# A change to a kernel

A Trainium2 kernel in Tile for eight cores. Each change is traced through the code before it is run; then its result is given, and at the end why.

## The inputs

From the reference program:

~~~python
kernel_name = 'mk_adaln_ffn_d2_seqx_r4_9e93fd'
~~~

The reference program's inputs, by name, type and shape, before any split over the cores:

~~~text
x: bfloat16 [32, 64, 1024]
cond_128: bfloat16 [32, 128]
fside_S_0: bfloat16 [64]
L0_cond_W0: bfloat16 [128, 128]
L0_cond_b0: bfloat16 [128]
L0_cond_W1: bfloat16 [128, 128]
L0_cond_b1: bfloat16 [128]
L0_cond_W2: bfloat16 [128, 8]
L0_cond_b2: bfloat16 [8]
L0_cond_weight: bfloat16 [8, 64, 64, 1]
L0_cond_bias_k: bfloat16 [8, 64]
L0_ffn_gate: bfloat16 [8, 16]
L0_ffn_kernel: bfloat16 [1024, 1024]
L0_ffn_bias: bfloat16 [1024]
L0_ffn_lora_A: bfloat16 [16, 32, 1024]
L0_ffn_lora_B: bfloat16 [16, 1024, 32]
L0_ffn_lora_A_shared: bfloat16 [32, 1024]
L0_ffn_lora_B_shared: bfloat16 [1024, 32]
L1_cond_weight: bfloat16 [64, 16, 9]
L1_cond_c_weight: bfloat16 [64, 128]
L1_ffn_w12: bfloat16 [2048, 1024]
L1_ffn_b12: bfloat16 [2048]
L1_ffn_w3: bfloat16 [1024, 1024]
L1_ffn_b3: bfloat16 [1024]
~~~

## The kernel

This version passes the check below.

~~~python
import concourse.bass as bass
import concourse.tile as tile
from concourse import mybir
BF = mybir.dt.bfloat16
F32 = mybir.dt.float32
AF = mybir.ActivationFunctionType
ALU = mybir.AluOpType
AX = mybir.AxisListType
GROUPS = [list(range(8))]
ALL = ("core_a", "core_b", "hbm")
from concourse.libnrt import (
    PhysicalAddress,
    get_dma_mask_from_physical,
    logical_to_physical_core_id,
)
ENG = mybir.EngineType
def input_shard_spec():
    return {
        "x": (ALL, None, None),
        "cond_128": (ALL, None),
        "L0_ffn_lora_A": (None, None, ALL),
        "L0_ffn_lora_B": (None, ALL, None),
        "L1_ffn_w12": (ALL, None),
        "L1_ffn_w3": (ALL, None),
    }
def kernel(tc, ins, outs):
    nc = tc.nc
    out = outs[0][:, :, :]
    ins = {k: v[tuple(slice(None) for _ in v.shape)] for k, v in ins.items()}
    with (
        tc.sbuf_pool(name="const", bufs=1) as cp,
        tc.sbuf_pool(name="work", bufs=3) as wp,
        tc.psum_pool(name="ptr", bufs=2) as ptr,
        tc.psum_pool(name="psm", bufs=2) as psm,
        tc.psum_pool(name="pmm", bufs=4) as pmm,
    ):
        abr = cp.tile([128, 8, 64], BF, name="abr")
        W12T = [cp.tile([128, 8, 8, 128], BF, name=f"W12T{a}") for a in range(2)]
        W3T = cp.tile([128, 8, 8, 128], BF, name="W3T")
        gat = [cp.tile([128, 8, 1024], BF, name="gat0"),
               cp.tile([128, 8, 512], BF, name="gat1"), cp.tile([128, 8, 512], BF, name="gat2")]
        with (
            tc.collective(replica_groups=GROUPS,
                          shared_outs=[abr[:], W12T[0][:], W12T[1][:], W3T[:]] + [g[:] for g in gat],
                          sems=7) as cc,
            tc.manual_schedule(engines={ENG.PE, ENG.DVE, ENG.Activation, ENG.Pool, ENG.SP}),
        ):
            _body(tc, nc, ins, out, cc, cp, wp, ptr, psm, pmm, abr, W12T, W3T, gat)
def _body(tc, nc, ins, out, cc, cp, wp, ptr, psm, pmm, abr, W12T, W3T, gat):
    V, S, G, T, SP = nc.vector, nc.scalar, nc.gpsimd, nc.tensor, nc.sync
    condT = cp.tile([128, 4], BF, name="condT")
    SP.dma_start(out=condT[:], in_=ins["cond_128"].rearrange("b d -> d b"), allow_slow_non_contiguous=True)
    W0 = cp.tile([128, 128], BF, name="W0")
    SP.dma_start(out=W0[:], in_=ins["L0_cond_W0"])
    w12n = cp.tile([128, 2, 1024], BF, name="w12n")
    SP.dma_start(out=w12n[:], in_=ins["L1_ffn_w12"].rearrange("(a p) l -> p a l", a=2))
    w3n = cp.tile([128, 1024], BF, name="w3n")
    SP.dma_start(out=w3n[:], in_=ins["L1_ffn_w3"])
    xs = cp.tile([128, 2, 1024], BF, name="xs")
    SP.dma_start(out=xs[:], in_=ins["x"].flatten_outer_dims().rearrange("(p q) h -> q p h", p=2))
    ker = cp.tile([128, 8, 1024], BF, name="ker")
    kv = ins["L0_ffn_kernel"].rearrange("(c p) n -> p c n", p=128)
    for c in range(0, 8, 2):
        SP.dma_start(out=ker[:, c:c + 2, :], in_=kv[:, c:c + 2, :])
    b12r = cp.tile([16, 128], BF, name="b12r")
    SP.dma_start(out=b12r[:], in_=ins["L1_ffn_b12"].rearrange("(t p) -> t p", p=128))
    b3b = cp.tile([128, 1024], BF, name="b3b")
    SP.dma_start(out=b3b[:], in_=ins["L1_ffn_b3"].rearrange("(u n) -> u n", u=1).broadcast_to([128, 1024]))
    dummy = cp.tile([1, 8], F32, name="dummy")
    V.memset(dummy[:], 0.0)
    b01 = cp.tile([128, 2], BF, name="b01")
    S.dma_start(out=b01[:, 0:1], in_=ins["L0_cond_b0"].rearrange("(p u) -> p u", u=1))
    W1 = cp.tile([128, 128], BF, name="W1")
    S.dma_start(out=W1[:], in_=ins["L0_cond_W1"])
    S.activation(dummy[:], dummy[:], AF.Erf)
    W2 = cp.tile([128, 8], BF, name="W2")
    S.dma_start(out=W2[:], in_=ins["L0_cond_W2"])
    Wl = cp.tile([128, 4, 64], BF, name="Wl")
    S.dma_start(out=Wl[:], in_=ins["L0_cond_weight"].rearrange("k o i u -> (k o) (i u)").rearrange("(c p) i -> p c i", p=128))
    G.dma_start(out=b01[:, 1:2], in_=ins["L0_cond_b1"].rearrange("(p u) -> p u", u=1))
    b2 = cp.tile([1, 8], BF, name="b2")
    G.dma_start(out=b2[:], in_=ins["L0_cond_b2"].rearrange("(u k) -> u k", u=1))
    gatb = cp.tile([128, 128], BF, name="gatb")
    G.dma_start(out=gatb[:], in_=ins["L0_ffn_gate"].rearrange("g n -> (g n)").rearrange("(u n) -> u n", u=1).broadcast_to([128, 128]))
    ident = cp.tile([128, 128], BF, name="ident")
    G.memset(ident[:], 0.0)
    G.affine_select(out=ident[:], in_=ident[:], compare_op=ALU.not_equal, fill=1.0,
                    base=0, pattern=[[-1, 128]], channel_multiplier=1)
    lA = cp.tile([128, 4, 128], BF, name="lA")
    G.dma_start(out=lA[:], in_=ins["L0_ffn_lora_A"].rearrange("n r h -> (n r) h").rearrange("(c p) h -> p c h", p=128))
    lB = cp.tile([128, 16, 32], BF, name="lB")
    G.dma_start(out=lB[:], in_=ins["L0_ffn_lora_B"].rearrange("n o r -> o n r"))
    bkc = cp.tile([128, 4], BF, name="bkc")
    G.dma_start(out=bkc[:], in_=ins["L0_cond_bias_k"].rearrange("k o -> (k o)").rearrange("(c p) -> p c", p=128), allow_slow_non_contiguous=True)
    BD = cp.tile([128, 2, 128], BF, name="BD")
    G.memset(BD[:], 0.0)
    lAs = cp.tile([32, 1024], BF, name="lAs")
    G.dma_start(out=lAs[:], in_=ins["L0_ffn_lora_A_shared"])
    lBs = cp.tile([128, 8, 32], BF, name="lBs")
    G.dma_start(out=lBs[:], in_=ins["L0_ffn_lora_B_shared"].rearrange("(j p) r -> p j r", j=8))
    cw = cp.tile([64, 16, 9], BF, name="cw")
    G.dma_start(out=cw[:], in_=ins["L1_cond_weight"])
    mask = cp.tile([64, 4], F32, name="mask")
    G.memset(mask[:], 1.0)
    G.affine_select(out=mask[:], in_=mask[:], compare_op=ALU.is_ge, fill=0.0, base=0,
                    pattern=[[-16, 4]], channel_multiplier=1)
    G.affine_select(out=mask[:], in_=mask[:], compare_op=ALU.is_ge, fill=0.0, base=15,
                    pattern=[[16, 4]], channel_multiplier=-1)
    E = cp.tile([64, 11, 64], BF, name="E")
    G.memset(E[:], 0.0)
    X2 = cp.tile([128, 4, 516], BF, name="X2")
    G.memset(X2[:, :, 0:2], 0.0)
    G.memset(X2[:, :, 514:516], 0.0)
    ones1 = cp.tile([1, 128], BF, name="ones1")
    V.memset(ones1[:], 1.0)
    AxT = cp.tile([65, 256], BF, name="AxT")
    V.memset(AxT[64:65, :], 1.0)
    ident2 = cp.tile([128, 64], BF, name="ident2")
    idr = cp.tile([128, 32], BF, name="idr")
    b01s = cp.tile([128, 2], F32, name="b01s")
    b01f = cp.tile([128, 2], F32, name="b01f")
    def gelu(Wt, rhs, j):
        V.tensor_scalar_mul(b01s[:, j:j + 1], b01[:, j:j + 1], 0.7071067811865476)
        V.tensor_copy(b01f[:, j:j + 1], b01[:, j:j + 1])
        ps = psm.tile([128, 4], F32, name="mlp", tag="sm")
        T.matmul(ps[:], Wt[:], rhs, start=True, stop=True)
        e = cp.tile([128, 4], F32, name=f"erf{j}")
        S.activation(e[:], ps[:], AF.Erf, bias=b01s[:, j:j + 1], scale=0.7071067811865476)
        u = cp.tile([128, 4], F32, name=f"gu{j}")
        V.tensor_scalar(u[:], ps[:], b01f[:, j:j + 1], 0.5, op0=ALU.add, op1=ALU.mult)
        h = cp.tile([128, 4], BF, name=f"gh{j}")
        V.scalar_tensor_tensor(h[:], e[:], 1.0, u[:], op0=ALU.add, op1=ALU.mult)
        return h
    h1 = gelu(W0, condT[:], 0)
    V.tensor_copy(ident2[0:64, :], ident[0:64, 0:64])
    V.tensor_copy(ident2[64:128, :], ident[64:128, 64:128])
    h2 = gelu(W1, h1[:], 1)
    pl = psm.tile([4, 8], F32, name="logit", tag="sm")
    T.matmul(pl[:], ones1[:, 0:4], b2[:], start=True, stop=False)
    T.matmul(pl[:], h2[:], W2[:], start=False, stop=True)
    w12o = [cp.tile([128, 8, 128], BF, name=f"w12o{a}") for a in range(2)]
    def w12_transposes(a):
        pt = ptr.tile([128, 8, 128], BF, name="ptw", tag="tr")
        for lc in range(8):
            tt, s = lc // 2, lc % 2
            T.transpose(pt[:, lc, :], w12n[:, a, tt * 256 + s:tt * 256 + s + 255:2], ident[:])
        return pt
    mx = cp.tile([4, 1], F32, name="mx")
    V.reduce_max(mx[:], pl[:], axis=AX.X)
    nmx = cp.tile([4, 1], F32, name="nmx")
    V.tensor_scalar_mul(nmx[:], mx[:], -1.0)
    sp = cp.tile([4, 8], F32, name="sp")
    sn = cp.tile([4, 8], F32, name="sn")
    S.activation(sn[:], pl[:], AF.Sigmoid, bias=mx[:], scale=-1.0)
    S.activation(sp[:], pl[:], AF.Sigmoid, bias=nmx[:], scale=1.0)
    V.reciprocal(sn[:], sn[:])
    ex = cp.tile([4, 8], F32, name="ex")
    sm = cp.tile([4, 1], F32, name="smx")
    V.scalar_tensor_tensor(ex[:], sp[:], 1.0, sn[:], op0=ALU.mult, op1=ALU.mult, accum_out=sm[:])
    V.reciprocal(sm[:], sm[:])
    att = cp.tile([4, 8], BF, name="att")
    V.tensor_scalar_mul(att[:], ex[:], sm[:])
    attx = cp.tile([4, 8, 64], BF, name="attx")
    V.tensor_copy(attx[:], att[:].unsqueeze(2).broadcast_to([4, 8, 64]))
    pt0 = w12_transposes(0)
    S.copy(w12o[0][:], pt0[:])
    patt = psm.tile([128, 4, 4], F32, name="patt", tag="sm")
    for c in range(4):
        T.matmul(patt[:, c, :], attx[:, 2 * c:2 * c + 2, :], ident[0:4, 0:4], start=True, stop=True)
    pt1 = w12_transposes(1)
    S.copy(w12o[1][:], pt1[:])
    attb = cp.tile([128, 4, 4], BF, name="attb")
    V.tensor_copy(attb[:], patt[:])
    D = cp.tile([128, 4, 4, 64], BF, name="D")
    Wd2 = cp.tile([128, 4, 2, 64], BF, name="Wd2")
    G.tensor_copy(Wd2[:, :, 0, :], Wl[:])
    G.tensor_copy(Wd2[:, :, 1, :], Wl[:])
    bkx = cp.tile([128, 4, 128], BF, name="bkx")
    G.tensor_copy(bkx[:], bkc[:].unsqueeze(2).broadcast_to([128, 4, 128]))
    for c in range(4):
        V.tensor_tensor(D[:, c], ident2[:].unsqueeze(1).broadcast_to([128, 4, 64]),
                        attb[:, c].unsqueeze(2).broadcast_to([128, 4, 64]), op=ALU.mult)
    pag = psm.tile([128, 4, 64], F32, name="pag", tag="sm")
    for c in range(4):
        T.matmul(pag[:], Wd2[:, c], D[:, c], start=(c == 0), stop=(c == 3))
    pab = psm.tile([128, 256], F32, name="pab", tag="sm")
    for c in range(4):
        T.matmul(pab[:], bkx[:, c], D[:, c], start=(c == 0), stop=(c == 3))
    V.tensor_copy(BD[0:64, :, 0:64], pag[0:64].rearrange("i (p b) o -> i p b o", b=2)[:, :, 0, :])
    S.copy(BD[64:128, :, 64:128], pag[64:128].rearrange("i (p b) o -> i p b o", b=2)[:, :, 1, :])
    aggb = cp.tile([128, 256], F32, name="aggb")
    S.copy(aggb[:], pab[:])
    gsel = cp.tile([128, 4, 8], BF, name="gsel")
    gv = gatb[:].rearrange("p (g c n) -> p n c g", g=8, c=4)
    for n in range(4):
        V.tensor_copy(idr[n * 32:(n + 1) * 32, :], ident[n * 32:(n + 1) * 32, n * 32:(n + 1) * 32])
        V.tensor_copy(gsel[n * 32:(n + 1) * 32], gv[n * 32:(n + 1) * 32, n])
    G8 = cp.tile([128, 4, 8, 32], BF, name="G8")
    V.tensor_tensor(G8[:], idr[:].unsqueeze(1).unsqueeze(1).broadcast_to([128, 4, 8, 32]),
                    gsel[:].unsqueeze(3).broadcast_to([128, 4, 8, 32]), op=ALU.mult)
    plb = ptr.tile([128, 4, 128], BF, name="plb", tag="tr")
    for c in range(4):
        T.transpose(plb[:, c, :], lB[:, 4 * c:4 * c + 4, :], ident[:])
    lBT = cp.tile([128, 4, 128], BF, name="lBT")
    S.copy(lBT[:], plb[:])
    pab8 = pmm.tile([128, 2, 8, 32], F32, name="pab8", tag="mm")
    for c in range(4):
        T.matmul(pab8[:, 0], lA[:, c, :], G8[:, c], start=(c == 0), stop=(c == 3))
    for c in range(4):
        T.matmul(pab8[:, 1], lBT[:, c, :], G8[:, c], start=(c == 0), stop=(c == 3))
    abo = cp.tile([128, 8, 64], BF, name="abo")
    S.copy(abo[:].rearrange("p g (u r) -> p u g r", u=2), pab8[:])
    sems = cc.sems
    inc = cc.remote_dma_broadcast_einops(abr[:], abo[:], remote_sem=sems[0], rearrange="R p S f -> S p R f")
    cc.wait_inc(sems[0], inc, acquire=[abr[:]])
    def bcast(dst, src, sem):
        inc = cc.remote_dma_broadcast_einops(dst[:].rearrange("p r c m -> p r (c m)"), src[:].rearrange("p c m -> p (c m)"),
                                             remote_sem=sem, repeat="R p f -> S p R f")
        cc.wait_inc(sem, inc, acquire=[dst[:]])
    for a in range(2):
        bcast(W12T[a], w12o[a], sems[1 + a])
    ccw = cp.tile([64, 128], BF, name="ccw")
    G.dma_start(out=ccw[:], in_=ins["L1_cond_c_weight"])
    fsr = cp.tile([1, 64], BF, name="fsr")
    G.dma_start(out=fsr[:], in_=ins["fside_S_0"].rearrange("(u o) -> u o", u=1))
    BT = cp.tile([65, 1024], BF, name="BT")
    G.dma_start(out=BT[64:65, :], in_=ins["L0_ffn_bias"].rearrange("(u n) -> u n", u=1))
    for g in range(4):
        G.tensor_scalar(E[:, 1:10, g * 16:(g + 1) * 16], cw[:].rearrange("o i k -> o k i"), mask[:, g:g + 1], None,
                        op0=ALU.mult)
    o0T = cp.tile([128, 8, 256], BF, name="o0T")
    for p in range(2):
        for hh in range(2):
            ps = pmm.tile([128, 4, 128], F32, name="po0", tag="mm")
            for j in range(4):
                ht = hh * 4 + j
                T.matmul(ps[:, j, :], xs[:, p, ht * 128:(ht + 1) * 128], BD[:, p, :], start=True, stop=True)
            V.tensor_tensor(o0T[:, hh * 4:hh * 4 + 4, p * 128:(p + 1) * 128], ps[:],
                            aggb[:, p * 128:(p + 1) * 128].unsqueeze(1).broadcast_to([128, 4, 128]), op=ALU.add)
    w3o = cp.tile([128, 8, 128], BF, name="w3o")
    pt = ptr.tile([128, 8, 128], BF, name="ptw3", tag="tr")
    for c in range(8):
        T.transpose(pt[:, c, :], w3n[:, c * 128:(c + 1) * 128], ident[:])
    S.copy(w3o[:], pt[:])
    bcast(W3T, w3o, sems[3])
    x1 = cp.tile([128, 2, 1024], BF, name="x1")
    xr = cp.tile([128, 2, 1024], BF, name="xr")
    cT = cp.tile([128, 4, 2, 256], BF, name="cT")
    def ffn0_main(p):
        pss = [pmm.tile([128, 512], F32, name=f"pf0_{nh}", tag="mm") for nh in range(2)]
        for kc in range(8):
            for nh in range(2):
                T.matmul(pss[nh][:], o0T[:, kc, p * 128:(p + 1) * 128], ker[:, kc, nh * 512:(nh + 1) * 512],
                         start=(kc == 0), stop=False)
        return pss
    def ffn0_close(p, pss):
        for nh in range(2):
            T.matmul(pss[nh][:], AxT[:, p * 128:(p + 1) * 128], BT[:, nh * 512:(nh + 1) * 512], start=False, stop=True)
        for nh in range(2):
            V.tensor_tensor(x1[:, p, nh * 512:(nh + 1) * 512], pss[nh][:], xs[:, p, nh * 512:(nh + 1) * 512], op=ALU.add)
            for b2_ in range(2):
                for q in range(2):
                    src = x1[b2_ * 64:(b2_ + 1) * 64, p, nh * 512 + q:nh * 512 + q + 511:2]
                    dst = X2[q * 64:(q + 1) * 64, p * 2 + b2_, 2 + nh * 256:2 + nh * 256 + 256]
                    (S.copy if q == 0 else V.tensor_copy)(dst, src)
        G.tensor_tensor(xr[:, p, :], x1[:, p, :], b3b[:], op=ALU.add)
    f0 = ffn0_main(0)
    AT = cp.tile([128, 8, 64], BF, name="AT")
    pas = psm.tile([128, 8, 32], F32, name="pas", tag="sm")
    for ht in range(8):
        T.matmul(pas[:, ht, :], lAs[:, ht * 128:(ht + 1) * 128], ident[0:32, 0:32], start=True, stop=True)
    S.copy(AT[:, :, 32:64], pas[:])
    S.copy(AT[:, :, 0:32], abr[:, :, 0:32])
    Bcat = cp.tile([128, 8, 64], BF, name="Bcat")
    V.tensor_copy(Bcat[:, :, 32:64], lBs[:])
    V.tensor_copy(Bcat[:, :, 0:32], abr[:, :, 32:64])
    px = psm.tile([64, 256], F32, name="px", tag="sm")
    for ht in range(8):
        T.matmul(px[:], AT[:, ht, :], o0T[:, ht, :], start=(ht == 0), stop=(ht == 7))
    S.copy(AxT[0:64, :], px[:])
    pb = ptr.tile([64, 8, 128], BF, name="pb", tag="tr")
    for j in range(8):
        T.transpose(pb[:, j, :], Bcat[:, j, :], ident[:])
    V.tensor_copy(BT[0:64, :], pb[:].rearrange("r j p -> r (j p)"))
    f1 = ffn0_main(1)
    ffn0_close(0, f0)
    Wd = cp.tile([128, 5, 128], BF, name="Wd")
    pw = ptr.tile([128, 5, 2, 64], BF, name="pw", tag="tr")
    for d in range(5):
        for s in range(2):
            k1 = 2 * (d - 2) - s + 5
            T.transpose(pw[:, d, s, :], E[:, k1:k1 + 2, :], ident[0:64, 0:64])
    S.copy(Wd[:], pw[:].rearrange("p d s o -> p d (s o)"))
    ffn0_close(1, f1)
    ccT = cp.tile([128, 64], BF, name="ccT")
    pc = ptr.tile([128, 80], BF, name="pc", tag="tr")
    T.transpose(pc[:, 0:64], ccw[:], ident[0:64, 0:64])
    T.transpose(pc[:, 64:80], b12r[:], ident[0:16, 0:16])
    b12f = cp.tile([128, 16], F32, name="b12f")
    S.copy(ccT[:], pc[:, 0:64])
    S.copy(b12f[:], pc[:, 64:80])
    condx = cp.tile([128, 4, 128], BF, name="condx")
    G.tensor_copy(condx[:], condT[:].unsqueeze(2).broadcast_to([128, 4, 128]))
    pctx = psm.tile([128, 4, 64], F32, name="pctx", tag="sm")
    for b in range(4):
        T.matmul(pctx[:, b, :], condx[:, b, :], ccT[:], start=True, stop=False)
        T.matmul(pctx[:, b, :], ones1[:], fsr[:], start=False, stop=True)
    ctx = cp.tile([128, 4, 64], F32, name="ctx")
    S.copy(ctx[:], pctx[:])
    S.activation(dummy[:], dummy[:], AF.Silu)
    for p in range(2):
        for tt in range(4):
            ps = pmm.tile([128, 2, 2, 64], F32, name="pcv", tag="mm")
            for b2_ in range(2):
                b = p * 2 + b2_
                for d in range(5):
                    T.matmul(ps[:, b2_], X2[:, b, tt * 128 + d:tt * 128 + d + 128], Wd[:, d, :],
                             start=(d == 0), stop=(d == 4))
            V.tensor_tensor(
                cT[:, tt, :, p * 128:(p + 1) * 128].rearrange("t s (b o) -> t b s o", b=2), ps[:],
                ctx[:, p * 2:p * 2 + 2, :].unsqueeze(2).broadcast_to([128, 2, 2, 64]), op=ALU.add)
    x4 = cp.tile([128, 8, 256], BF, name="x4")
    order = [0, 2, 4, 6, 1, 3, 5, 7]
    def x12(p, mt):
        ps = pmm.tile([128, 2, 128], F32, name="p12", tag="mm")
        for u in range(2):
            for lc in range(8):
                T.matmul(ps[:, u, :], W12T[mt % 2][:, u * 4 + mt // 2, lc, :],
                         cT[:, lc // 2, lc % 2, p * 128:(p + 1) * 128], start=(lc == 0), stop=(lc == 7))
        sl = wp.tile([128, 128], F32, name="sl")
        S.activation(sl[:], ps[:, 0, :], AF.Silu, bias=b12f[:, mt:mt + 1])
        V.scalar_tensor_tensor(x4[:, mt, p * 128:(p + 1) * 128], ps[:, 1, :], b12f[:, 8 + mt:9 + mt], sl[:],
                               op0=ALU.add, op1=ALU.mult)
    og = [cp.tile([128, 1024], BF, name="og0"), cp.tile([128, 512], BF, name="og1"), cp.tile([128, 512], BF, name="og2")]
    def w3(p, nh):
        ps = pmm.tile([128, 512], F32, name="p3", tag="mm")
        for i, mc in enumerate(order):
            T.matmul(ps[:], x4[:, mc, p * 128:(p + 1) * 128], W3T[:, nh * 4:nh * 4 + 4, mc, :],
                     start=(i == 0), stop=(i == 7))
        dst = og[0][:, nh * 512:(nh + 1) * 512] if p == 0 else og[1 + nh][:]
        V.tensor_tensor(dst, ps[:], xr[:, p, nh * 512:(nh + 1) * 512], op=ALU.add)
    for mt in order:
        x12(0, mt)
    x12(1, order[0])
    w3(0, 0)
    w3(0, 1)
    for mt in order[1:]:
        x12(1, mt)
    w3(1, 0)
    w3(1, 1)
    ov = out.flatten_outer_dims().rearrange("(r a q) h -> q r a h", a=2, q=128)
    dst = [ov[:, :, 0, :], ov[:, :, 1, 0:512], ov[:, :, 1, 512:1024]]
    for arm in tc.SwitchCoreId([ENG.Pool, ENG.SP], n=256):
        rank = arm.logical % 8
        node = arm.node_id_4
        def phys(r):
            return logical_to_physical_core_id(arm.logical - rank + r, node, trn_type="TRN2")
        pa = PhysicalAddress.from_phys(phys(0))
        total = sum(get_dma_mask_from_physical(phys(r), phys(0)).bit_count() for r in range(8))
        mask_ = get_dma_mask_from_physical(phys(rank), phys(0))
        for k in range(3):
            cc.remote_dma(gat[k][:, rank, :], og[k][:], remote_sem=sems[4 + k], pid=pa.pnc,
                          routing_id=pa.rid, dma_engine_mask=mask_)
            if rank == 0:
                cc.wait_inc(sems[4 + k], total, acquire=[gat[k][:]])
                SP.dma_start(out=dst[k], in_=gat[k][:])
~~~

## The check

Each version is built for the chip and then run in the instruction-level simulator with its race detector on. The run must end, and the outputs must be finite and agree with the reference within bounds. A version can fail by a data race, a semaphore race, a deadlock, NaN or inf, wrong values, a read of memory that it has not written, or a refusal by the build. The simulator fills memory that was never written with NaN and refuses most reads of bytes that still belong to an earlier tile. Tile gives a tile its slot at its first write; tiles of one tag take their slots in the order in which the code first writes them, while other ready work may be reordered; a deadlock over slots is found when the kernel is built.

## Change 1, to the kernel above

~~~diff
--- before.py
+++ after.py
@@ -37,21 +37,24 @@
         abr = cp.tile([128, 8, 64], BF, name="abr")
         W12T = [cp.tile([128, 8, 8, 128], BF, name=f"W12T{a}") for a in range(2)]
         W3T = cp.tile([128, 8, 8, 128], BF, name="W3T")
-        gat = [cp.tile([128, 8, 1024], BF, name="gat0"),
-               cp.tile([128, 8, 512], BF, name="gat1"), cp.tile([128, 8, 512], BF, name="gat2")]
+        gat = [cp.tile([128, 8, 1024], BF, name="gat0")] + [cp.tile([128, 8, 256], BF, name=f"gat{k}") for k in range(1, 5)]
         with (
             tc.collective(replica_groups=GROUPS,
                           shared_outs=[abr[:], W12T[0][:], W12T[1][:], W3T[:]] + [g[:] for g in gat],
-                          sems=7) as cc,
+                          sems=9) as cc,
             tc.manual_schedule(engines={ENG.PE, ENG.DVE, ENG.Activation, ENG.Pool, ENG.SP}),
         ):
             _body(tc, nc, ins, out, cc, cp, wp, ptr, psm, pmm, abr, W12T, W3T, gat)
 def _body(tc, nc, ins, out, cc, cp, wp, ptr, psm, pmm, abr, W12T, W3T, gat):
     V, S, G, T, SP = nc.vector, nc.scalar, nc.gpsimd, nc.tensor, nc.sync
+    warm = cp.tile([128, 512], BF, name="warm")
+    V.memset(warm[:], 0.0)
     condT = cp.tile([128, 4], BF, name="condT")
     SP.dma_start(out=condT[:], in_=ins["cond_128"].rearrange("b d -> d b"), allow_slow_non_contiguous=True)
     W0 = cp.tile([128, 128], BF, name="W0")
     SP.dma_start(out=W0[:], in_=ins["L0_cond_W0"])
+    W1 = cp.tile([128, 128], BF, name="W1")
+    SP.dma_start(out=W1[:], in_=ins["L0_cond_W1"])
     w12n = cp.tile([128, 2, 1024], BF, name="w12n")
     SP.dma_start(out=w12n[:], in_=ins["L1_ffn_w12"].rearrange("(a p) l -> p a l", a=2))
     w3n = cp.tile([128, 1024], BF, name="w3n")
@@ -60,54 +63,54 @@
     SP.dma_start(out=xs[:], in_=ins["x"].flatten_outer_dims().rearrange("(p q) h -> q p h", p=2))
     ker = cp.tile([128, 8, 1024], BF, name="ker")
     kv = ins["L0_ffn_kernel"].rearrange("(c p) n -> p c n", p=128)
-    for c in range(0, 8, 2):
+    for c in range(0, 6, 2):
         SP.dma_start(out=ker[:, c:c + 2, :], in_=kv[:, c:c + 2, :])
-    b12r = cp.tile([16, 128], BF, name="b12r")
-    SP.dma_start(out=b12r[:], in_=ins["L1_ffn_b12"].rearrange("(t p) -> t p", p=128))
-    b3b = cp.tile([128, 1024], BF, name="b3b")
-    SP.dma_start(out=b3b[:], in_=ins["L1_ffn_b3"].rearrange("(u n) -> u n", u=1).broadcast_to([128, 1024]))
     dummy = cp.tile([1, 8], F32, name="dummy")
     V.memset(dummy[:], 0.0)
     b01 = cp.tile([128, 2], BF, name="b01")
     S.dma_start(out=b01[:, 0:1], in_=ins["L0_cond_b0"].rearrange("(p u) -> p u", u=1))
-    W1 = cp.tile([128, 128], BF, name="W1")
-    S.dma_start(out=W1[:], in_=ins["L0_cond_W1"])
+    S.dma_start(out=b01[:, 1:2], in_=ins["L0_cond_b1"].rearrange("(p u) -> p u", u=1))
     S.activation(dummy[:], dummy[:], AF.Erf)
     W2 = cp.tile([128, 8], BF, name="W2")
     S.dma_start(out=W2[:], in_=ins["L0_cond_W2"])
-    Wl = cp.tile([128, 4, 64], BF, name="Wl")
-    S.dma_start(out=Wl[:], in_=ins["L0_cond_weight"].rearrange("k o i u -> (k o) (i u)").rearrange("(c p) i -> p c i", p=128))
-    G.dma_start(out=b01[:, 1:2], in_=ins["L0_cond_b1"].rearrange("(p u) -> p u", u=1))
+    ident = cp.tile([128, 128], BF, name="ident")
+    G.memset(ident[:], 0.0)
+    G.affine_select(out=ident[:], in_=ident[:], compare_op=ALU.not_equal, fill=1.0,
+                    base=0, pattern=[[-1, 128]], channel_multiplier=1)
     b2 = cp.tile([1, 8], BF, name="b2")
     G.dma_start(out=b2[:], in_=ins["L0_cond_b2"].rearrange("(u k) -> u k", u=1))
     gatb = cp.tile([128, 128], BF, name="gatb")
     G.dma_start(out=gatb[:], in_=ins["L0_ffn_gate"].rearrange("g n -> (g n)").rearrange("(u n) -> u n", u=1).broadcast_to([128, 128]))
-    ident = cp.tile([128, 128], BF, name="ident")
-    G.memset(ident[:], 0.0)
-    G.affine_select(out=ident[:], in_=ident[:], compare_op=ALU.not_equal, fill=1.0,
-                    base=0, pattern=[[-1, 128]], channel_multiplier=1)
+    lB = cp.tile([128, 16, 32], BF, name="lB")
+    G.dma_start(out=lB[:], in_=ins["L0_ffn_lora_B"].rearrange("n o r -> o n r"))
     lA = cp.tile([128, 4, 128], BF, name="lA")
     G.dma_start(out=lA[:], in_=ins["L0_ffn_lora_A"].rearrange("n r h -> (n r) h").rearrange("(c p) h -> p c h", p=128))
-    lB = cp.tile([128, 16, 32], BF, name="lB")
-    G.dma_start(out=lB[:], in_=ins["L0_ffn_lora_B"].rearrange("n o r -> o n r"))
+    Wl = cp.tile([128, 4, 64], BF, name="Wl")
+    G.dma_start(out=Wl[:], in_=ins["L0_cond_weight"].rearrange("k o i u -> (k o) (i u)").rearrange("(c p) i -> p c i", p=128))
     bkc = cp.tile([128, 4], BF, name="bkc")
     G.dma_start(out=bkc[:], in_=ins["L0_cond_bias_k"].rearrange("k o -> (k o)").rearrange("(c p) -> p c", p=128), allow_slow_non_contiguous=True)
     BD = cp.tile([128, 2, 128], BF, name="BD")
     G.memset(BD[:], 0.0)
+    E = cp.tile([64, 11, 64], BF, name="E")
+    G.memset(E[:], 0.0)
+    cw = cp.tile([64, 16, 9], BF, name="cw")
+    G.dma_start(out=cw[:], in_=ins["L1_cond_weight"])
     lAs = cp.tile([32, 1024], BF, name="lAs")
     G.dma_start(out=lAs[:], in_=ins["L0_ffn_lora_A_shared"])
-    lBs = cp.tile([128, 8, 32], BF, name="lBs")
-    G.dma_start(out=lBs[:], in_=ins["L0_ffn_lora_B_shared"].rearrange("(j p) r -> p j r", j=8))
-    cw = cp.tile([64, 16, 9], BF, name="cw")
-    G.dma_start(out=cw[:], in_=ins["L1_cond_weight"])
     mask = cp.tile([64, 4], F32, name="mask")
     G.memset(mask[:], 1.0)
     G.affine_select(out=mask[:], in_=mask[:], compare_op=ALU.is_ge, fill=0.0, base=0,
                     pattern=[[-16, 4]], channel_multiplier=1)
     G.affine_select(out=mask[:], in_=mask[:], compare_op=ALU.is_ge, fill=0.0, base=15,
                     pattern=[[16, 4]], channel_multiplier=-1)
-    E = cp.tile([64, 11, 64], BF, name="E")
-    G.memset(E[:], 0.0)
+    lBs = cp.tile([128, 8, 32], BF, name="lBs")
+    G.dma_start(out=lBs[:], in_=ins["L0_ffn_lora_B_shared"].rearrange("(j p) r -> p j r", j=8))
+    BT = cp.tile([65, 1024], BF, name="BT")
+    G.dma_start(out=BT[64:65, :], in_=ins["L0_ffn_bias"].rearrange("(u n) -> u n", u=1))
+    ccw = cp.tile([64, 128], BF, name="ccw")
+    G.dma_start(out=ccw[:], in_=ins["L1_cond_c_weight"])
+    fsr = cp.tile([1, 64], BF, name="fsr")
+    G.dma_start(out=fsr[:], in_=ins["fside_S_0"].rearrange("(u o) -> u o", u=1))
     X2 = cp.tile([128, 4, 516], BF, name="X2")
     G.memset(X2[:, :, 0:2], 0.0)
     G.memset(X2[:, :, 514:516], 0.0)
@@ -119,6 +122,11 @@
     idr = cp.tile([128, 32], BF, name="idr")
     b01s = cp.tile([128, 2], F32, name="b01s")
     b01f = cp.tile([128, 2], F32, name="b01f")
+    wps = pmm.tile([128, 512], F32, name="wps", tag="mm")
+    def warmup(n, cols):
+        for _ in range(n):
+            T.matmul(wps[:, 0:cols], warm[:, 0:128], warm[:, 0:cols], start=True, stop=True)
+    warmup(6, 512)
     def gelu(Wt, rhs, j):
         V.tensor_scalar_mul(b01s[:, j:j + 1], b01[:, j:j + 1], 0.7071067811865476)
         V.tensor_copy(b01f[:, j:j + 1], b01[:, j:j + 1])
@@ -132,9 +140,13 @@
         V.scalar_tensor_tensor(h[:], e[:], 1.0, u[:], op0=ALU.add, op1=ALU.mult)
         return h
     h1 = gelu(W0, condT[:], 0)
+    warmup(4, 256)
     V.tensor_copy(ident2[0:64, :], ident[0:64, 0:64])
     V.tensor_copy(ident2[64:128, :], ident[64:128, 64:128])
+    for n in range(4):
+        V.tensor_copy(idr[n * 32:(n + 1) * 32, :], ident[n * 32:(n + 1) * 32, n * 32:(n + 1) * 32])
     h2 = gelu(W1, h1[:], 1)
+    warmup(4, 256)
     pl = psm.tile([4, 8], F32, name="logit", tag="sm")
     T.matmul(pl[:], ones1[:, 0:4], b2[:], start=True, stop=False)
     T.matmul(pl[:], h2[:], W2[:], start=False, stop=True)
@@ -160,49 +172,45 @@
     V.reciprocal(sm[:], sm[:])
     att = cp.tile([4, 8], BF, name="att")
     V.tensor_scalar_mul(att[:], ex[:], sm[:])
-    attx = cp.tile([4, 8, 64], BF, name="attx")
-    V.tensor_copy(attx[:], att[:].unsqueeze(2).broadcast_to([4, 8, 64]))
     pt0 = w12_transposes(0)
     S.copy(w12o[0][:], pt0[:])
-    patt = psm.tile([128, 4, 4], F32, name="patt", tag="sm")
-    for c in range(4):
-        T.matmul(patt[:, c, :], attx[:, 2 * c:2 * c + 2, :], ident[0:4, 0:4], start=True, stop=True)
-    pt1 = w12_transposes(1)
-    S.copy(w12o[1][:], pt1[:])
-    attb = cp.tile([128, 4, 4], BF, name="attb")
-    V.tensor_copy(attb[:], patt[:])
-    D = cp.tile([128, 4, 4, 64], BF, name="D")
-    Wd2 = cp.tile([128, 4, 2, 64], BF, name="Wd2")
-    G.tensor_copy(Wd2[:, :, 0, :], Wl[:])
-    G.tensor_copy(Wd2[:, :, 1, :], Wl[:])
-    bkx = cp.tile([128, 4, 128], BF, name="bkx")
-    G.tensor_copy(bkx[:], bkc[:].unsqueeze(2).broadcast_to([128, 4, 128]))
-    for c in range(4):
-        V.tensor_tensor(D[:, c], ident2[:].unsqueeze(1).broadcast_to([128, 4, 64]),
-                        attb[:, c].unsqueeze(2).broadcast_to([128, 4, 64]), op=ALU.mult)
-    pag = psm.tile([128, 4, 64], F32, name="pag", tag="sm")
-    for c in range(4):
-        T.matmul(pag[:], Wd2[:, c], D[:, c], start=(c == 0), stop=(c == 3))
-    pab = psm.tile([128, 256], F32, name="pab", tag="sm")
-    for c in range(4):
-        T.matmul(pab[:], bkx[:, c], D[:, c], start=(c == 0), stop=(c == 3))
-    V.tensor_copy(BD[0:64, :, 0:64], pag[0:64].rearrange("i (p b) o -> i p b o", b=2)[:, :, 0, :])
-    S.copy(BD[64:128, :, 64:128], pag[64:128].rearrange("i (p b) o -> i p b o", b=2)[:, :, 1, :])
-    aggb = cp.tile([128, 256], F32, name="aggb")
-    S.copy(aggb[:], pab[:])
-    gsel = cp.tile([128, 4, 8], BF, name="gsel")
-    gv = gatb[:].rearrange("p (g c n) -> p n c g", g=8, c=4)
-    for n in range(4):
-        V.tensor_copy(idr[n * 32:(n + 1) * 32, :], ident[n * 32:(n + 1) * 32, n * 32:(n + 1) * 32])
-        V.tensor_copy(gsel[n * 32:(n + 1) * 32], gv[n * 32:(n + 1) * 32, n])
-    G8 = cp.tile([128, 4, 8, 32], BF, name="G8")
-    V.tensor_tensor(G8[:], idr[:].unsqueeze(1).unsqueeze(1).broadcast_to([128, 4, 8, 32]),
-                    gsel[:].unsqueeze(3).broadcast_to([128, 4, 8, 32]), op=ALU.mult)
     plb = ptr.tile([128, 4, 128], BF, name="plb", tag="tr")
     for c in range(4):
         T.transpose(plb[:, c, :], lB[:, 4 * c:4 * c + 4, :], ident[:])
     lBT = cp.tile([128, 4, 128], BF, name="lBT")
     S.copy(lBT[:], plb[:])
+    patt = psm.tile([128, 4, 4], F32, name="patt", tag="sm")
+    for c in range(4):
+        T.matmul(patt[:, c, :], att[:, 2 * c:2 * c + 2].unsqueeze(2).broadcast_to([4, 2, 64]), ident[0:4, 0:4],
+                 start=True, stop=True)
+    attb = cp.tile([128, 4, 4], BF, name="attb")
+    V.tensor_copy(attb[:], patt[:])
+    D = cp.tile([128, 4, 4, 64], BF, name="D")
+    for p in range(2):
+        V.tensor_tensor(D[:, :, 2 * p:2 * p + 2], ident2[:].unsqueeze(1).unsqueeze(1).broadcast_to([128, 4, 2, 64]),
+                        attb[:, :, 2 * p:2 * p + 2].unsqueeze(3).broadcast_to([128, 4, 2, 64]), op=ALU.mult)
+    pt1 = w12_transposes(1)
+    S.copy(w12o[1][:], pt1[:])
+    aggb = cp.tile([128, 256], F32, name="aggb")
+    for p in range(2):
+        pag = psm.tile([128, 2, 64], F32, name="pag", tag="sm")
+        for c in range(4):
+            T.matmul(pag[:], Wl[:, c].unsqueeze(1).broadcast_to([128, 2, 64]), D[:, c, 2 * p:2 * p + 2],
+                     start=(c == 0), stop=(c == 3))
+        pab = psm.tile([128, 128], F32, name="pab", tag="sm")
+        for c in range(4):
+            T.matmul(pab[:], bkc[:, c:c + 1].broadcast_to([128, 128]), D[:, c, 2 * p:2 * p + 2],
+                     start=(c == 0), stop=(c == 3))
+        V.tensor_copy(BD[0:64, p, 0:64], pag[0:64, 0, :])
+        S.copy(BD[64:128, p, 64:128], pag[64:128, 1, :])
+        S.copy(aggb[:, p * 128:(p + 1) * 128], pab[:])
+    gsel = cp.tile([128, 4, 8], BF, name="gsel")
+    gv = gatb[:].rearrange("p (g c n) -> p n c g", g=8, c=4)
+    for n in range(4):
+        V.tensor_copy(gsel[n * 32:(n + 1) * 32], gv[n * 32:(n + 1) * 32, n])
+    G8 = cp.tile([128, 4, 8, 32], BF, name="G8")
+    V.tensor_tensor(G8[:], idr[:].unsqueeze(1).unsqueeze(1).broadcast_to([128, 4, 8, 32]),
+                    gsel[:].unsqueeze(3).broadcast_to([128, 4, 8, 32]), op=ALU.mult)
     pab8 = pmm.tile([128, 2, 8, 32], F32, name="pab8", tag="mm")
     for c in range(4):
         T.matmul(pab8[:, 0], lA[:, c, :], G8[:, c], start=(c == 0), stop=(c == 3))
@@ -217,17 +225,13 @@
         inc = cc.remote_dma_broadcast_einops(dst[:].rearrange("p r c m -> p r (c m)"), src[:].rearrange("p c m -> p (c m)"),
                                              remote_sem=sem, repeat="R p f -> S p R f")
         cc.wait_inc(sem, inc, acquire=[dst[:]])
+    G.dma_start(out=ker[:, 6:8, :], in_=kv[:, 6:8, :])
     for a in range(2):
         bcast(W12T[a], w12o[a], sems[1 + a])
-    ccw = cp.tile([64, 128], BF, name="ccw")
-    G.dma_start(out=ccw[:], in_=ins["L1_cond_c_weight"])
-    fsr = cp.tile([1, 64], BF, name="fsr")
-    G.dma_start(out=fsr[:], in_=ins["fside_S_0"].rearrange("(u o) -> u o", u=1))
-    BT = cp.tile([65, 1024], BF, name="BT")
-    G.dma_start(out=BT[64:65, :], in_=ins["L0_ffn_bias"].rearrange("(u n) -> u n", u=1))
-    for g in range(4):
-        G.tensor_scalar(E[:, 1:10, g * 16:(g + 1) * 16], cw[:].rearrange("o i k -> o k i"), mask[:, g:g + 1], None,
-                        op0=ALU.mult)
+    b12r = cp.tile([16, 128], BF, name="b12r")
+    SP.dma_start(out=b12r[:], in_=ins["L1_ffn_b12"].rearrange("(t p) -> t p", p=128))
+    b3b = cp.tile([128, 1024], BF, name="b3b")
+    SP.dma_start(out=b3b[:], in_=ins["L1_ffn_b3"].rearrange("(u n) -> u n", u=1).broadcast_to([128, 1024]))
     o0T = cp.tile([128, 8, 256], BF, name="o0T")
     for p in range(2):
         for hh in range(2):
@@ -246,9 +250,10 @@
     x1 = cp.tile([128, 2, 1024], BF, name="x1")
     xr = cp.tile([128, 2, 1024], BF, name="xr")
     cT = cp.tile([128, 4, 2, 256], BF, name="cT")
-    def ffn0_main(p):
-        pss = [pmm.tile([128, 512], F32, name=f"pf0_{nh}", tag="mm") for nh in range(2)]
-        for kc in range(8):
+    def ffn0_main(p, k0, k1, pss=None):
+        if pss is None:
+            pss = [pmm.tile([128, 512], F32, name=f"pf0_{nh}", tag="mm") for nh in range(2)]
+        for kc in range(k0, k1):
             for nh in range(2):
                 T.matmul(pss[nh][:], o0T[:, kc, p * 128:(p + 1) * 128], ker[:, kc, nh * 512:(nh + 1) * 512],
                          start=(kc == 0), stop=False)
@@ -264,15 +269,37 @@
                     dst = X2[q * 64:(q + 1) * 64, p * 2 + b2_, 2 + nh * 256:2 + nh * 256 + 256]
                     (S.copy if q == 0 else V.tensor_copy)(dst, src)
         G.tensor_tensor(xr[:, p, :], x1[:, p, :], b3b[:], op=ALU.add)
-    f0 = ffn0_main(0)
+    for g in range(4):
+        V.tensor_scalar(E[:, 1:10, g * 16:(g + 1) * 16], cw[:].rearrange("o i k -> o k i"), mask[:, g:g + 1], None,
+                        op0=ALU.mult)
+    f0 = ffn0_main(0, 0, 6)
     AT = cp.tile([128, 8, 64], BF, name="AT")
     pas = psm.tile([128, 8, 32], F32, name="pas", tag="sm")
     for ht in range(8):
         T.matmul(pas[:, ht, :], lAs[:, ht * 128:(ht + 1) * 128], ident[0:32, 0:32], start=True, stop=True)
     S.copy(AT[:, :, 32:64], pas[:])
-    S.copy(AT[:, :, 0:32], abr[:, :, 0:32])
+    Wd = cp.tile([128, 5, 128], BF, name="Wd")
+    pw = ptr.tile([128, 5, 2, 64], BF, name="pw", tag="tr")
+    for d in range(5):
+        for s in range(2):
+            k1 = 2 * (d - 2) - s + 5
+            T.transpose(pw[:, d, s, :], E[:, k1:k1 + 2, :], ident[0:64, 0:64])
+    S.copy(Wd[:], pw[:].rearrange("p d s o -> p d (s o)"))
+    ccT = cp.tile([128, 64], BF, name="ccT")
+    pc = ptr.tile([128, 64], BF, name="pc", tag="tr")
+    T.transpose(pc[:], ccw[:], ident[0:64, 0:64])
+    S.copy(ccT[:], pc[:])
+    ffn0_main(0, 6, 8, f0)
+    pctx = psm.tile([128, 4, 64], F32, name="pctx", tag="sm")
+    for b in range(4):
+        T.matmul(pctx[:, b, :], condT[:, b:b + 1].broadcast_to([128, 128]), ccT[:], start=True, stop=False)
+        T.matmul(pctx[:, b, :], ones1[:], fsr[:], start=False, stop=True)
+    ctx = cp.tile([128, 4, 64], F32, name="ctx")
+    S.copy(ctx[:], pctx[:])
     Bcat = cp.tile([128, 8, 64], BF, name="Bcat")
     V.tensor_copy(Bcat[:, :, 32:64], lBs[:])
+    f1 = ffn0_main(1, 0, 4)
+    S.copy(AT[:, :, 0:32], abr[:, :, 0:32])
     V.tensor_copy(Bcat[:, :, 0:32], abr[:, :, 32:64])
     px = psm.tile([64, 256], F32, name="px", tag="sm")
     for ht in range(8):
@@ -282,31 +309,14 @@
     for j in range(8):
         T.transpose(pb[:, j, :], Bcat[:, j, :], ident[:])
     V.tensor_copy(BT[0:64, :], pb[:].rearrange("r j p -> r (j p)"))
-    f1 = ffn0_main(1)
+    ffn0_main(1, 4, 6, f1)
     ffn0_close(0, f0)
-    Wd = cp.tile([128, 5, 128], BF, name="Wd")
-    pw = ptr.tile([128, 5, 2, 64], BF, name="pw", tag="tr")
-    for d in range(5):
-        for s in range(2):
-            k1 = 2 * (d - 2) - s + 5
-            T.transpose(pw[:, d, s, :], E[:, k1:k1 + 2, :], ident[0:64, 0:64])
-    S.copy(Wd[:], pw[:].rearrange("p d s o -> p d (s o)"))
+    ffn0_main(1, 6, 8, f1)
     ffn0_close(1, f1)
-    ccT = cp.tile([128, 64], BF, name="ccT")
-    pc = ptr.tile([128, 80], BF, name="pc", tag="tr")
-    T.transpose(pc[:, 0:64], ccw[:], ident[0:64, 0:64])
-    T.transpose(pc[:, 64:80], b12r[:], ident[0:16, 0:16])
     b12f = cp.tile([128, 16], F32, name="b12f")
-    S.copy(ccT[:], pc[:, 0:64])
-    S.copy(b12f[:], pc[:, 64:80])
-    condx = cp.tile([128, 4, 128], BF, name="condx")
-    G.tensor_copy(condx[:], condT[:].unsqueeze(2).broadcast_to([128, 4, 128]))
-    pctx = psm.tile([128, 4, 64], F32, name="pctx", tag="sm")
-    for b in range(4):
-        T.matmul(pctx[:, b, :], condx[:, b, :], ccT[:], start=True, stop=False)
-        T.matmul(pctx[:, b, :], ones1[:], fsr[:], start=False, stop=True)
-    ctx = cp.tile([128, 4, 64], F32, name="ctx")
-    S.copy(ctx[:], pctx[:])
+    pc2 = ptr.tile([128, 16], BF, name="pc2", tag="tr")
+    T.transpose(pc2[:], b12r[:], ident[0:16, 0:16])
+    S.copy(b12f[:], pc2[:])
     S.activation(dummy[:], dummy[:], AF.Silu)
     for p in range(2):
         for tt in range(4):
@@ -331,36 +341,38 @@
         S.activation(sl[:], ps[:, 0, :], AF.Silu, bias=b12f[:, mt:mt + 1])
         V.scalar_tensor_tensor(x4[:, mt, p * 128:(p + 1) * 128], ps[:, 1, :], b12f[:, 8 + mt:9 + mt], sl[:],
                                op0=ALU.add, op1=ALU.mult)
-    og = [cp.tile([128, 1024], BF, name="og0"), cp.tile([128, 512], BF, name="og1"), cp.tile([128, 512], BF, name="og2")]
-    def w3(p, nh):
+    og = [cp.tile([128, 1024], BF, name="og0")] + [cp.tile([128, 256], BF, name=f"og{k}") for k in range(1, 5)]
+    def w3(p, c0, c1):
         ps = pmm.tile([128, 512], F32, name="p3", tag="mm")
         for i, mc in enumerate(order):
-            T.matmul(ps[:], x4[:, mc, p * 128:(p + 1) * 128], W3T[:, nh * 4:nh * 4 + 4, mc, :],
+            T.matmul(ps[:, 0:c1 - c0], x4[:, mc, p * 128:(p + 1) * 128], W3T[:, c0 // 128:c1 // 128, mc, :],
                      start=(i == 0), stop=(i == 7))
-        dst = og[0][:, nh * 512:(nh + 1) * 512] if p == 0 else og[1 + nh][:]
-        V.tensor_tensor(dst, ps[:], xr[:, p, nh * 512:(nh + 1) * 512], op=ALU.add)
+        dst = og[0][:, c0:c1] if p == 0 else og[1 + c0 // 256][:]
+        V.tensor_tensor(dst, ps[:, 0:c1 - c0], xr[:, p, c0:c1], op=ALU.add)
     for mt in order:
         x12(0, mt)
     x12(1, order[0])
-    w3(0, 0)
-    w3(0, 1)
+    w3(0, 0, 512)
+    w3(0, 512, 1024)
     for mt in order[1:]:
         x12(1, mt)
-    w3(1, 0)
-    w3(1, 1)
+    for q in range(4):
+        w3(1, q * 256, (q + 1) * 256)
     ov = out.flatten_outer_dims().rearrange("(r a q) h -> q r a h", a=2, q=128)
-    dst = [ov[:, :, 0, :], ov[:, :, 1, 0:512], ov[:, :, 1, 512:1024]]
+    dst = [ov[:, :, 0, :]] + [ov[:, :, 1, q * 256:(q + 1) * 256] for q in range(4)]
     for arm in tc.SwitchCoreId([ENG.Pool, ENG.SP], n=256):
         rank = arm.logical % 8
         node = arm.node_id_4
         def phys(r):
             return logical_to_physical_core_id(arm.logical - rank + r, node, trn_type="TRN2")
         pa = PhysicalAddress.from_phys(phys(0))
-        total = sum(get_dma_mask_from_physical(phys(r), phys(0)).bit_count() for r in range(8))
+        total = sum(get_dma_mask_from_physical(phys(r), phys(0)).bit_count() for r in range(1, 8))
         mask_ = get_dma_mask_from_physical(phys(rank), phys(0))
-        for k in range(3):
-            cc.remote_dma(gat[k][:, rank, :], og[k][:], remote_sem=sems[4 + k], pid=pa.pnc,
-                          routing_id=pa.rid, dma_engine_mask=mask_)
+        for k in range(5):
             if rank == 0:
+                SP.dma_start(out=dst[k][:, 0, :], in_=og[k][:])
                 cc.wait_inc(sems[4 + k], total, acquire=[gat[k][:]])
-                SP.dma_start(out=dst[k], in_=gat[k][:])
+                SP.dma_start(out=dst[k][:, 1:8, :], in_=gat[k][:, 1:8, :])
+            else:
+                cc.remote_dma(gat[k][:, rank, :], og[k][:], remote_sem=sems[4 + k], pid=pa.pnc,
+                              routing_id=pa.rid, dma_engine_mask=mask_)
~~~

### Trace

1. The hunks, in order.
 - `gat`: one tile [128,8,1024] and four [128,8,256]; `sems=9`.
 - `warm` is added with a DVE memset; `W1` moves to SP; `b12r`, `b3b` and the last quarter of `ker` leave the early SP loads.
 - `b01[:,1:2]` moves to the ACT queue; the Pool loads are reordered; `BT`, `ccw`, `fsr` move earlier.
 - `wps` (tag "mm") with 6 + 4 + 4 warm-up matmuls; the `idr` copies move earlier.
 - `attx`, `Wd2`, `bkx`, `condx` become step-0 matmul operands; `D`, `pag`, `pab` are split by `p`; `plb` goes ahead of `patt`.
 - `ker[:, 6:8]` loads on Pool after the `abr` exchange; the `E` fill moves from Pool to DVE.
 - `ffn0_main` takes a K range; the `Wd`, `ccT`, `ctx` blocks move up; `pc` splits into `pc` and `pc2`.
 - `w3` takes column bounds; the second half of the output leaves in four quarters; rank 0 stores its own part directly.

2. Space. `gat` was 16 + 8 + 8 KiB per partition and is now 16 + 4×4 = 32 KiB, so no growth; `og` stays 2 + 4×0.5 = 4 KiB. `warm` adds 1 KiB, while `attx`, `Wd2`, `bkx` and `condx` are removed. PSUM stays 2+2+4 banks; `wps` is 512 fp32, one bank.

3. Does `wps` hold a "mm" bank for ever? Its last write is the second `warmup(4, 256)`. First writes under "mm" run wps, pab8, four po0, two pf0 for `f0`, two for `f1`, so slots 0, 1, 2,3,0,1, 2,3, 0,1. Slot 0 is wanted again by the third po0, long after the final warm-up on the same PE queue. Nothing reads `wps`, so its contents do not matter, and `warm` is fully written by `V.memset(warm[:], 0.0)`. The next occupant, pab8, has its own bank.

4. "sm", two slots: mlp 0, mlp 1, logit 0, patt 1, pag 0, pab 1, pag 0, pab 1, pas 0, pctx 1, px 0. Could the second pag wait on something behind it? It waits for the first pag's readers, `V.tensor_copy(BD[0:64, 0, ...])` and the ACT copy to BD, which need the four earlier matmuls and no later one. pab likewise is freed by `S.copy(aggb[:, 0:128], pab[:])`. No reader stands behind the later writer on its own queue.

5. "tr", two slots: pt0, plb, pt1, ptw3, pw, pc, pb, pc2. ACT copies go w12o[0], lBT, w12o[1], w3o, Wd, ccT in PE's order; pb is drained by DVE, pc2 by ACT. pt1 waits for `S.copy(w12o[0][:], pt0[:])`, issued earlier. pc2 follows pc, whose copy `ccT` precedes the abr wait on ACT. That ring drains.

6. Step-0 stationary operands. `att[:, 2*c:2*c+2].unsqueeze(2).broadcast_to([4, 2, 64])` gives M = 128, K = 4, with the same values as `attx`. `Wl[:, c]` broadcast [128,2,64] equals Wd2; `bkc[:, c:c+1]` broadcast is bkx; `condT[:, b:b+1]` broadcast is condx. Are they legal? The partition is still dim 0, and only free steps are 0. The Trainium skill's tensor-engine page gives the fast-weight-load column step range as -1,023 to 1,024, which contains 0. Nothing in the printed lines makes the step fail.

7. Values of the split aggregation. `D[:, :, 2p:2p+2]` is [128,4,2,64] from `ident2` and `attb[:, :, 2p:2p+2]`: three free dims, like `G8`, both inputs starting at partition 0. For p=1 the moving operand `D[:, c, 2:4]` has 128 columns; pag is [128,2,64]. `BD[0:64,1,0:64]` takes sample 2 and `BD[64:128,1,64:128]` takes `pag[64:128,1,:]`, sample 3. That is the old selection `(p b)`, b = 0 and 1. aggb columns 128..255 receive pab of p=1. Same numbers.

8. Accumulation split. `f0 = ffn0_main(0, 0, 6)` opens with `start=(kc == 0)`; `ffn0_main(0, 6, 8, f0)` has kc 6 and 7, start False; `ffn0_close` ends it. Between them PE writes pas, pw and pc. Could one of those `start=True` clear f0's bits? The Trainium skill's PSUM page limits the clear to the output's own bank, and these are other pools' banks. f1 runs kc 0–3, 4–5, 6–7 with px and pb between, and the closing of f0 touches only f0's two banks. Every kc occurs once for each p. pctx opens and closes each b before the next, on disjoint columns.

9. Moved reads and their writers. `idr` copies read `ident`, written on Pool earlier in the code. `E` is fully zeroed by Pool, then DVE fills slots 1..9 from `cw` and `mask`; the pw transposes follow in the code, reading indices k1 from 0 (d=0, s=1) to 9+1 = 10, within 11. `BT[64:65]` is loaded by DMA and rows 0..63 by DVE before `ffn0_close(0, f0)`. `ccw` and `fsr` precede pctx. `b12r` is loaded before pc2; b3b before `xr`. W1 and b01 column 1 are issued before `gelu(W1, ...)`. All are tile accesses that Tile orders across engines.

10. Can the late `ker[:, 6:8]` close a cycle across cores? It sits on Pool behind the abr send and possibly its wait. Every core's abo depends on pab8, lA, lBT and G8, none on ker. PE reaches kc 6 after all those matmuls and after the w12 and w3 transposes. ACT's first abr read, `S.copy(AT[:, :, 0:32], abr...)`, comes after the w3o copy, so the W3T send is not held by it. No loop.

11. `w3(1, q*256, (q+1)*256)`: q=0 reads `W3T[:, 0:2, mc, :]`, q=3 `W3T[:, 6:8, ...]`; 2×128 columns match `ps[:, 0:256]`. `og[1 + c0 // 256]` runs 1..4; p=0 writes og[0] columns 0..511 and 512..1023. dst[4] covers columns 768..1023.

12. Gather. Indices `sems[4 + k]` reach 8, and nine exist. Rank 0 no longer sends, and `total` sums r in range(1, 8), exactly the senders left. Does rank 0 read its unwritten `gat[k][:, 0, :]`? The store is `gat[k][:, 1:8, :]`, and row 0 goes from `og[k]` to `dst[k][:, 0, :]`; the DRAM rows are disjoint. Each remaining sender writes its own `[:, rank, :]`. Each k has its own semaphore, so no other stream's increments can fill a count. A leftover 8-sender count would hang here, but the range change removes it. The inner handshake of `cc` is not printed; the wait sits in rank 0's arm exactly as before.

13. Weighing. No slot cycle, stale read, lost bit or miscounted semaphore was found. The riskiest new access is the partial gather at rank 0, closed by `range(1, 8)` together with `gat[k][:, 1:8, :]`; next are the step-0 stationary operands, whose legality rests partly on the builder. The forecast is a pass.

Verdict before the run: it passes the check (chance of passing: 84 in 100).

### Result

The version was refused by the build.

~~~text
AssertionError: matmul: the stationary operand (lhsT) lowers to [[8, 4], [1, 2], [0, 64]], which must be a [K, M] pattern with exactly one free dimension (got 3 dims including the partition dim); slice or rearrange lhsT so its free dims merge (the compiler back end: "RHS AP can only have one free dimension")
~~~

## Trying a fix

The build refuses the stationary operand of a `patt` matmul. `att` has rows of 8, so `att[:, 2 * c:2 * c + 2].unsqueeze(2).broadcast_to([4, 2, 64])` lowers to partition dim `[8, 4]` and free dims `[1, 2]` and `[0, 64]`. Steps 1 and 0 do not merge, and lhsT may have exactly one free dimension. The change set this off by dropping `attx`. The same slip stands in the `pag` matmul: `Wl[:, c].unsqueeze(1).broadcast_to([128, 2, 64])` has free dims `[0, 2]` and `[1, 64]`, which do not merge either. The broadcasts of `bkc` and `condT` each have a single free dim `[0, 128]`, so they stay. A repair has to supply 128 contiguous columns for both bad operands: `attx` and `Wd2` are materialised again, while the split by `p` remains.

~~~diff
--- before.py
+++ after.py
@@ -173,4 +173,6 @@
     att = cp.tile([4, 8], BF, name="att")
     V.tensor_scalar_mul(att[:], ex[:], sm[:])
+    attx = cp.tile([4, 8, 64], BF, name="attx")
+    V.tensor_copy(attx[:], att[:].unsqueeze(2).broadcast_to([4, 8, 64]))
     pt0 = w12_transposes(0)
     S.copy(w12o[0][:], pt0[:])
@@ -182,8 +184,10 @@
     patt = psm.tile([128, 4, 4], F32, name="patt", tag="sm")
     for c in range(4):
-        T.matmul(patt[:, c, :], att[:, 2 * c:2 * c + 2].unsqueeze(2).broadcast_to([4, 2, 64]), ident[0:4, 0:4],
-                 start=True, stop=True)
+        T.matmul(patt[:, c, :], attx[:, 2 * c:2 * c + 2, :], ident[0:4, 0:4], start=True, stop=True)
     attb = cp.tile([128, 4, 4], BF, name="attb")
     V.tensor_copy(attb[:], patt[:])
+    Wd2 = cp.tile([128, 4, 2, 64], BF, name="Wd2")
+    G.tensor_copy(Wd2[:, :, 0, :], Wl[:])
+    G.tensor_copy(Wd2[:, :, 1, :], Wl[:])
     D = cp.tile([128, 4, 4, 64], BF, name="D")
     for p in range(2):
@@ -196,5 +200,5 @@
         pag = psm.tile([128, 2, 64], F32, name="pag", tag="sm")
         for c in range(4):
-            T.matmul(pag[:], Wl[:, c].unsqueeze(1).broadcast_to([128, 2, 64]), D[:, c, 2 * p:2 * p + 2],
+            T.matmul(pag[:], Wd2[:, c], D[:, c, 2 * p:2 * p + 2],
                      start=(c == 0), stop=(c == 3))
         pab = psm.tile([128, 128], F32, name="pab", tag="sm")
~~~

Both stationary operands again lower to one contiguous free dim of 128, as in the passing kernel. `attx` and `Wd2` add 1 KiB each per partition, beside the 1 KiB of `warm`, while `bkx` and `condx` stay removed. The two Pool copies need only `Wl` and precede the sends, so they close no cycle. The single step-0 dims of `bkc` and `condT` could still be refused, and the refused build has hidden the gather, so some risk remains. Chance of passing: 82 in 100.

The patched version passed the check.

The run confirms that the patched version builds and passes, with `bkc` and `condT` still broadcast; it was not run on a chip. The patch cures the fault for the check and gives up two of the four copies that the change removed. "A repair has to supply 128 contiguous columns" is false: one free dim suffices, as the kept `[0, 128]` shows. No run tested the `Wd2` hunk alone, so its need rests on the assertion's rule and not on a run.

## Why change 1 failed

The rule comes from the build's assertion: a matmul's stationary operand must be a [K, M] pattern whose free dims have merged into one. A single column repeated is one run at step 0, but a repeat beside a second stepped dim has no single step. Before the change, `attx` and `Wd2` stored the repeats, so each slice was contiguous in a partition and merged.

On a chip. The build refuses this version, so no program exists and nothing reaches a chip.

The trace in hindsight. Step 6 went wrong. It asked "Are they legal?" and answered "The partition is still dim 0, and only free steps are 0", then cited the fast-weight-load column step range. That range concerns one column step and says nothing about how many free dimensions the operand may have. The quoted answer also passes over the free dim at step 1 that the `att` and `Wl` views each keep beside the dim at step 0. The step treated four broadcasts as one kind, where writing each out in [step, count] would have parted these two from `bkc` and `condT`. Step 13 named the risk but left it resting on the builder.

Step 10 is also loose: "possibly its wait" puts a wait on Pool, but `cc.wait_inc` by default executes nothing and holds no engine; its conclusion of no loop is unaffected, and the patched version ran to its end.

To carry over. When a stored copy feeding a matmul's stationary operand is replaced by a broadcast view, write out its [step, count] list and check that the free dims merge into one: a repeat of a single column does, while a repeat combined with a second stepped dim does not.
